# Recommendation tower: embedding lookup, three pairwise interaction layers and an MLP

A Trainium2 kernel in raw Bass, and a series of changes to it. Each change is traced through the code, then its result is given.

The kernel handles 512 samples as 16 chunks of 32. The pool engine gathers embedding rows into `emb`, and the sync engine writes them to `scratch` and reads them back as `x_still` and as shifted windows in the three slots of `x_rot`. The vector engine multiplies windows by `x_near` (`x_still` for chunk 0), `h[0]` or `h[1]`; the tensor engine sums the products into `y[0]`, `y[1]` and `y[2]`, directly or through high and low parts that the scalar, pool and vector engines prepare. The scalar engine applies the bias and relu, hands half of a layer to the next through `h` and keeps the rest in `kept`, which the vector engine reduces into `feat` for the final MLP. Step `s` runs layer index 0 of chunk `s`, the first interaction of chunk `s + 1` and layer index 1 of chunk `s - 1`, and counting semaphores order every exchange between engines.

## The inputs

The reference program's inputs, by name, type and shape:

~~~text
dense_ctx: float32 [512, 16]
ids: int32 [512, 32]
tbl_0: float32 [12500, 16]
tbl_1: float32 [1000, 16]
tbl_2: float32 [12500, 16]
tbl_3: float32 [1250, 16]
tbl_4: float32 [1000, 16]
tbl_5: float32 [125000, 16]
tbl_6: float32 [1000, 16]
tbl_7: float32 [12500, 16]
tbl_8: float32 [125000, 16]
tbl_9: float32 [12500, 16]
tbl_10: float32 [1000, 16]
tbl_11: float32 [12500, 16]
tbl_12: float32 [1000, 16]
tbl_13: float32 [1250, 16]
tbl_14: float32 [1000, 16]
tbl_15: float32 [1250, 16]
tbl_16: float32 [1250, 16]
tbl_17: float32 [1250, 16]
tbl_18: float32 [1000, 16]
tbl_19: float32 [12500, 16]
tbl_20: float32 [125000, 16]
tbl_21: float32 [1000, 16]
tbl_22: float32 [1250, 16]
tbl_23: float32 [12500, 16]
tbl_24: float32 [12500, 16]
tbl_25: float32 [125000, 16]
tbl_26: float32 [125000, 16]
tbl_27: float32 [1000, 16]
tbl_28: float32 [125000, 16]
tbl_29: float32 [12500, 16]
tbl_30: float32 [12500, 16]
tbl_31: float32 [12500, 16]
W_top1: float32 [272, 512]
b_top1: float32 [512]
W_top2: float32 [512, 256]
b_top2: float32 [256]
W_top3: float32 [256, 1]
L0_rec_W0: float32 [128, 1024]
L0_rec_b0: float32 [128]
L0_rec_W1: float32 [128, 2048]
L0_rec_b1: float32 [128]
L0_rec_W2: float32 [128, 2048]
L0_rec_b2: float32 [128]
~~~

## The kernel

This version passes the check below.

~~~python
from contextlib import ExitStack
import numpy as np
import concourse.bass as bass
from concourse import mybir
F32 = mybir.dt.float32
F32R = mybir.dt.float32r
I32 = mybir.dt.int32
ALU = mybir.AluOpType
ACT = mybir.ActivationFunctionType
AX = mybir.AxisListType
P = 128
B, F, E = 512, 32, 16
O = 128
G = O // 2
D = 16
N1, N2 = 512, 256
Q = P // F
C = 512
BC = C // E
JC = BC // Q
CHUNKS = B // BC
S0 = [0, 8, 1, 9]
T = F * G // P
T0 = 4
TD, QD = 4, 1
REPS = 3
GT = 2
NG = T // GT
NG0 = T0 // GT + 1
KINDS = ["SPSDSSDP", "SPDSPSDS"]
USE = [[1, 0, 2, 3, 4, 7, 5, 6], [1, 2, 0, 3, 4, 6, 5, 7]]
ALL = [(layer, g) for layer in range(2) for g in range(NG)]
OF = {kind: [x for x in ALL if KINDS[x[0]][x[1]] == kind] for kind in "PSD"}
SPLIT = [x for x in ALL if x not in OF["P"]]
RING = {"P": 2,
        "rough S": 2,
        "rough D": 1,
        "parts S": 4,
        "parts D": 1}
assert all(sorted(order) == list(range(NG)) for order in USE)
assert all(len(OF[buf[-1]]) % n == 0 for buf, n in RING.items())
EARLY = 3
SLOTS = 3
STEPS = CHUNKS + 1
LAST_STEP = STEPS - 1
assert (STEPS - 5) % SLOTS == 0
LOTS = [(0, (CHUNKS - 2) * BC), ((CHUNKS - 2) * BC, B)]
LAST = LOTS[1][1] - LOTS[1][0]
MLP_AFTER = CHUNKS - 3
assert LOTS[0][1] == (MLP_AFTER + 1) * BC
def kind_of(layer, g):
    return KINDS[layer][g]
def slot(buf, layer, g):
    return OF[buf[-1]].index((layer, g)) % RING[buf]
def last_user(buf, s, edge, layer, g):
    same, ring = OF[buf[-1]], RING[buf]
    n = same.index((layer, g))
    while True:
        n -= ring
        back, (l, j) = -(n // len(same)), same[n % len(same)]
        if edge is None or edge == LAST_STEP:
            if not (edge and back == 0 and l == 0):
                return s - back - l, l, j
        elif edge - back < 0:
            return None
        elif edge - back - l >= 0:
            return s - back - l, l, j
def made(c, layer, g):
    return NG * c + g + 1
def used(c, layer, g):
    return NG * c + USE[layer].index(g) + 1
def high_done(c, layer, g):
    same = [j for l, j in SPLIT if l == layer]
    return len(same) * c + same.index(g) + 1
def low_done(c, layer, g):
    same = [j for l, j in OF[kind_of(layer, g)] if l == layer]
    return len(same) * c + same.index(g) + 1
def dlrm_tower(nc, ids, base, tables, dense, w0a, w0b, w0d, w_plain, w_split, cin_bias,
               top1, top1d, top2, bias2, top3, scratch, out):
    with ExitStack() as ctx:
        def sb(name, shape, dt=F32):
            return ctx.enter_context(nc.sbuf_tensor(name, shape, dt))
        def ps(name):
            return ctx.enter_context(nc.psum_tensor(name, [P, 512], F32))
        def sem(name):
            return ctx.enter_context(nc.semaphore(name))
        ids_sb = sb("ids_sb", [P, B // Q], I32)
        base_sb = sb("base_sb", [P, JC], I32)
        rows_sb = sb("rows_sb", [P, SLOTS, JC], I32)
        emb = sb("emb", [P, SLOTS, JC, E])
        x_still = sb("x_still", [P, C])
        x_rot = sb("x_rot", [P, SLOTS, T, C])
        prod0 = sb("prod0", [P, T0 + 1, C])
        prod = sb("prod", [P, RING["P"], GT, C])
        rough = sb("rough", [P, RING["rough S"], GT, C])
        high = {kind: sb(f"high_{kind}", [P, RING[f"parts {kind}"], GT, C], F32R) for kind in "SD"}
        low = {kind: sb(f"low_{kind}", [P, RING[f"parts {kind}"], GT, C], F32R) for kind in "SD"}
        w0_sb = sb("w0_sb", [P, T0, O])
        w0d_sb = sb("w0d_sb", [P, O])
        wp_sb = sb("wp_sb", [P, len(OF["P"]), GT, O])
        w_high = sb("w_high", [P, len(SPLIT), GT, O], F32R)
        w_low = sb("w_low", [P, len(SPLIT), GT, O], F32R)
        cb_sb = sb("cb_sb", [P, 3])
        kept = sb("kept", [P, 2, C])
        feat = sb("feat", [P, 2, B])
        top3_sb = sb("top3_sb", [P, N2 // P])
        b2_sb = sb("b2_sb", [P, N2 // P])
        before_x = x_rot[:, 2, T // 2:, :].rearrange("p t n -> p (t n)")
        w0t_sb = before_x[:, 0:T0 * O].rearrange("p (t o) -> p t o", o=O)
        w_stage = before_x[:, T0 * O:T0 * O + len(SPLIT) * GT * O]
        after_x = x_rot[:, MLP_AFTER % SLOTS, :, :].rearrange("p t n -> p (t n)")
        parts = {}
        for name, size in (("top1", 2 * N1), ("top1d", N1), ("top2", N1 // P * N2), ("dense", B),
                           ("hid1", N1 // P * LOTS[0][1]), ("hid2", N2 // P * LOTS[0][1]), ("y", B)):
            parts[name], after_x = after_x[:, 0:size], after_x[:, size:]
        top1_sb = parts["top1"].rearrange("p (k n) -> p k n", n=N1)
        top1d_sb = parts["top1d"][0:D + 1, :]
        top2_sb = parts["top2"].rearrange("p (k n) -> p k n", n=N2)
        dense_sb = parts["dense"][0:D + 1, :]
        hid1 = parts["hid1"].rearrange("p (n b) -> p n b", b=LOTS[0][1])
        hid2 = parts["hid2"].rearrange("p (n b) -> p n b", b=LOTS[0][1])
        y_sb = parts["y"][0:1, :]
        side = ctx.enter_context(nc.psum_tensor("side", [P, N1 // P, 512], F32))
        y = [side[:, 0, :], side[:, 1, :], ps("y2")]
        x_near = side[:, 2, :]
        h = [side[:, 3, :], ps("h1")]
        rough_d = ctx.enter_context(nc.psum_tensor("rough_d", [P, GT, C], F32))
        m = [x_near, y[0]]
        s_ids = sem("s_ids")
        s_rows = sem("s_rows")
        s_gather = [sem(f"s_gather{k}") for k in range(SLOTS)]
        s_store = sem("s_store")
        s_start = [sem("s_start0"), sem("s_start1")]
        s_x = [[sem(f"s_x{a}{b}") for b in range(2)] for a in range(SLOTS)]
        s_w0 = sem("s_w0")
        s_w0ready = sem("s_w0ready")
        s_wp = sem("s_wp")
        s_stage = sem("s_stage")
        s_whigh = sem("s_whigh")
        s_wlow = sem("s_wlow")
        s_cb = sem("s_cb")
        s_top = sem("s_top")
        s_made0 = sem("s_made0")
        s_used0 = sem("s_used0")
        s_made = [sem("s_made1"), sem("s_made2")]
        s_high = [sem("s_high1"), sem("s_high2")]
        s_low = {kind: [sem(f"s_low{kind}{n}") for n in (1, 2)] for kind in "SD"}
        s_used = [sem("s_used1"), sem("s_used2")]
        s_near = sem("s_near")
        s_h = [sem("s_h0"), sem("s_h1")]
        s_kept = [sem(f"s_kept{k}") for k in range(3)]
        s_feat = [sem(f"s_feat{k}") for k in range(3)]
        s_m1 = sem("s_m1")
        s_hid1 = sem("s_hid1")
        s_m2 = sem("s_m2")
        s_hid2 = sem("s_hid2")
        s_hid2b = sem("s_hid2b")
        s_m3 = sem("s_m3")
        s_ysb = sem("s_ysb")
        s_out = sem("s_out")
        block = ctx.enter_context(nc.Block())
        def over_steps(eng, step):
            for s in range(2):
                step(s, 0, s, s)
            with eng.Fori(0, (STEPS - 5) // SLOTS) as j:
                for s in range(2, 2 + SLOTS):
                    step(j * SLOTS + s, j + s // SLOTS, s % SLOTS, None)
            for s in range(STEPS - 3, STEPS):
                step(s, s // SLOTS, s % SLOTS, s)
        KEEP = [slice(0, G), slice(G, P), slice(0, P)]
        HAND = [slice(G, P), slice(0, G)]
        SHIFT16 = slice(F * QD, F * QD + F)
        def loads(i, k):
            return 16 * ((Q + 1) * (i + 1) - (k == 0))
        def still(c):
            v = scratch[c, 0:F, :]
            return bass.AP(v.tensor, v.offset, [[0, Q], [C, F], [1, C]])
        def windows(c, row, tiles):
            v = scratch[c, row:row + F, :]
            return bass.AP(v.tensor, v.offset, [[C, F], [2 * C, tiles], [1, C]])
        @block.sync
        def _(sp):
            sp.dma_start(ids_sb[:, :], ids).then_inc(s_ids, 16)
            sp.dma_start(base_sb[:, :], base).then_inc(s_ids, 16)
            sp.dma_start(w0_sb[:, :, :], w0a).then_inc(s_w0, 16)
            sp.dma_start(w0t_sb[:, :, :], w0b).then_inc(s_w0, 16)
            sp.dma_start(w0d_sb[SHIFT16, :], w0d).then_inc(s_w0, 16)
            sp.dma_start(cb_sb[:, :], cin_bias).then_inc(s_cb, 16)
            sp.dma_start(w_stage, w_split).then_inc(s_stage, 16)
            sp.dma_start(wp_sb[:, :, :, :], w_plain).then_inc(s_wp, 16)
            def store(c, i, k):
                sp.wait_ge(s_gather[k], 16 * JC * (i + 1))
                for rep in range(REPS):
                    sp.dma_start(scratch[c, F * rep:F * rep + F, :].rearrange("r (q n) -> q r n", q=Q),
                                 emb[:, k, :, :].rearrange("p j e -> p (j e)")).then_inc(s_store, 16)
                sp.wait_ge(s_store, 16 * REPS * (c + 1))
            def load(c, k, t0, t1, done):
                for q in range(Q):
                    sp.dma_start(x_rot[F * q:F * q + F, k, t0:t1, :],
                                 windows(c, S0[q] + 2 * t0, t1 - t0)).then_inc(done, 16)
            def fetch(c, i, k, half, prior):
                if half == 0:
                    sp.dma_start(x_still[:, :], still(c)).then_inc(s_x[k][0], 16)
                if prior:
                    sp.wait_ge(s_made[1], made(c - SLOTS, 1, (half + 1) * NG // 2 - 1))
                load(c, k, half * T // 2, (half + 1) * T // 2, s_x[k][half])
            store(0, 0, 0)
            sp.dma_start(x_still[:, :], still(0)).then_inc(s_start[0], 16)
            load(0, 0, 0, GT, s_start[0])
            load(0, 0, GT, T0 + 1, s_start[1])
            load(0, 0, T0 + 1, T // 2, s_x[0][0])
            fetch(0, 0, 0, 1, False)
            store(1, 0, 1)
            sp.wait_ge(s_made0, NG0)
            fetch(1, 0, 1, 0, False)
            fetch(1, 0, 1, 1, False)
            store(2, 0, 2)
            sp.wait_ge(s_near, 1)
            fetch(2, 0, 2, 0, False)
            sp.wait_ge(s_wlow, 1)
            fetch(2, 0, 2, 1, False)
            with sp.Fori(1, CHUNKS // SLOTS) as i:
                for k in range(SLOTS):
                    sp.wait_ge(s_near, i * SLOTS + k - 1)
                    store(i * SLOTS + k, i, k)
                    fetch(i * SLOTS + k, i, k, 0, True)
                    fetch(i * SLOTS + k, i, k, 1, True)
            for c in range(CHUNKS // SLOTS * SLOTS, CHUNKS):
                sp.wait_ge(s_near, c - 1)
                store(c, c // SLOTS, c % SLOTS)
                fetch(c, c // SLOTS, c % SLOTS, 0, True)
                fetch(c, c // SLOTS, c % SLOTS, 1, True)
            sp.wait_ge(s_made[1], NG * (MLP_AFTER + 1))
            for dst, src in ((top1_sb, top1.rearrange("(k p) n -> p k n", p=P)), (top1d_sb, top1d),
                             (top2_sb, top2.rearrange("(k p) n -> p k n", p=P)),
                             (top3_sb[:, :], top3), (b2_sb[:, :], bias2), (dense_sb, dense)):
                sp.dma_start(dst, src).then_inc(s_top, 16)
            sp.wait_ge(s_ysb, len(LOTS))
            sp.dma_start(out, y_sb).then_inc(s_out, 16)
            sp.wait_ge(s_out, 16)
        @block.gpsimd
        def _(pool):
            def number_rows(c, k, prior=True):
                if prior:
                    pool.wait_ge(s_store, 16 * REPS * (c - SLOTS + 1))
                nc.gpsimd.tensor_tensor(rows_sb[:, k, :], ids_sb[:, bass.ds(c * JC, JC)], base_sb[:, :],
                                        ALU.add).then_inc(s_rows, 1)
            def look_up(k):
                for j in range(JC):
                    nc.gpsimd.indirect_dma_start(
                        out=emb[:, k, j, :], out_offset=None, in_=tables,
                        in_offset=bass.IndirectOffsetOnAxis(ap=rows_sb[:, k, j:j + 1], axis=0),
                    ).then_inc(s_gather[k], 16)
            def take_low(c, layer, g):
                at = slot("parts S", layer, g)
                pool.wait_ge(s_high[layer], high_done(c, layer, g))
                nc.gpsimd.tensor_tensor(low["S"][:, at, :, :], rough[:, slot("rough S", layer, g), :, :],
                                        high["S"][:, at, :, :].bitcast(F32), ALU.subtract).then_inc(s_low["S"][layer], 1)
            def step(s, i, k, edge):
                ahead = edge is None or 0 < s < CHUNKS - 2
                k2 = (k + 2) % SLOTS
                if ahead:
                    number_rows(s + 2, k2)
                if edge != LAST_STEP:
                    s_groups = [g for l, g in OF["S"] if l == 0]
                    for g in s_groups:
                        if ahead and g == s_groups[-1]:
                            pool.wait_ge(s_rows, s + 3)
                        take_low(s, 0, g)
                if ahead:
                    look_up(k2)
                if edge != 0:
                    for g in [g for l, g in OF["S"] if l == 1]:
                        take_low(s - 1, 1, g)
            pool.wait_ge(s_ids, 32)
            for c in range(SLOTS):
                number_rows(c, c, False)
                pool.wait_ge(s_rows, c + 1)
                look_up(c)
            over_steps(pool, step)
        @block.vector
        def _(dve):
            dve.wait_ge(s_w0, 48)
            for part, tiles in ((slice(F, G), slice(0, 1)), (slice(G, P), slice(0, 1)), (slice(0, P), slice(1, T0))):
                nc.vector.tensor_tensor(w0_sb[part, tiles, :], w0_sb[part, tiles, :], w0t_sb[part, tiles, :],
                                        ALU.add).then_inc(s_w0ready, 1)
            dve.wait_ge(s_whigh, 1)
            nc.vector.tensor_tensor(w_low[:, :, :, :].rearrange("p k t o -> p (k t o)"), w_stage,
                                    w_high[:, :, :, :].rearrange("p k t o -> p (k t o)").bitcast(F32),
                                    ALU.subtract).then_inc(s_wlow, 1)
            def twice(v):
                return v.rearrange("p (a n) -> p a n", a=1).to_broadcast([P, GT, C])
            def layer0(c, k, first):
                near = x_still[:, :] if first else x_near[:, :]
                if not first:
                    dve.wait_ge(s_near, c)
                for g in range(NG0 - 1):
                    if first:
                        dve.wait_ge(s_start[g], 16 * (Q if g else Q + 1))
                    if not first:
                        dve.wait_ge(s_used0, NG0 * (c - 1) + g + 1)
                    nc.vector.tensor_tensor(prod0[:, GT * g:GT * g + GT, :], x_rot[:, k, GT * g:GT * g + GT, :],
                                            twice(near), ALU.mult).then_inc(s_made0, 1)
                if not first:
                    dve.wait_ge(s_used0, NG0 * c)
                nc.vector.tensor_tensor(prod0[SHIFT16, T0, :], x_rot[SHIFT16, k, TD, :], near[SHIFT16, :],
                                        ALU.mult).then_inc(s_made0, 1)
            def make(s, k, edge, layer, g):
                kind = kind_of(layer, g)
                buf = {"P": "P", "S": "rough S", "D": "rough D"}[kind]
                dst = {"P": prod, "S": rough}[kind][:, slot(buf, layer, g), :, :] if kind != "D" else rough_d[:, :, :]
                last = last_user(buf, s, edge, layer, g)
                if last and kind == "P":
                    dve.wait_ge(s_used[last[1]], used(*last))
                elif last:
                    dve.wait_ge(s_low[kind][last[1]], low_done(*last))
                nc.vector.tensor_tensor(dst, x_rot[:, (k - layer) % SLOTS, GT * g:GT * g + GT, :],
                                        twice(h[layer][:, :]), ALU.mult).then_inc(s_made[layer], 1)
            def take_low(c, layer, g):
                at = slot("parts D", layer, g)
                dve.wait_ge(s_high[layer], high_done(c, layer, g))
                nc.vector.tensor_tensor(low["D"][:, at, :, :], rough_d[:, :, :],
                                        high["D"][:, at, :, :].bitcast(F32), ALU.subtract).then_inc(s_low["D"][layer], 1)
            def sum_lanes(c, layer):
                part = KEEP[layer]
                dve.wait_ge(s_kept[layer], c + 1)
                nc.vector.tensor_reduce(feat[part, layer // 2, bass.ds(c * BC, BC)],
                                        kept[part, layer // 2, :].rearrange("p (b e) -> p b e", e=E),
                                        AX.X, ALU.add).then_inc(s_feat[layer], 1)
            def scores(lot):
                a, b = LOTS[lot]
                dve.wait_ge(s_m3, lot + 1)
                nc.vector.tensor_copy(y_sb[:, a:b], m[0][0:1, 0:b - a]).then_inc(s_ysb, 1)
            def step(s, i, k, edge):
                if edge != LAST_STEP:
                    dve.wait_ge(s_h[0], 2 * (s + 1))
                    if edge == 0:
                        dve.wait_ge(s_x[0][0], loads(0, 0))
                    for g in range(NG):
                        if g == NG // 2:
                            dve.wait_ge(s_x[k][1], 16 * Q * (i + 1))
                        make(s, k, edge, 0, g)
                        if g and kind_of(0, g - 1) == "D":
                            take_low(s, 0, g - 1)
                        if g == SUM2_AFTER and edge not in (0, 1):
                            sum_lanes(s - 2, 2)
                        if g == SUM0_AFTER:
                            sum_lanes(s, 0)
                if edge is None or s + 1 < CHUNKS:
                    layer0(s + 1, (k + 1) % SLOTS, False)
                if edge == 0:
                    sum_lanes(0, 1)
                    return
                dve.wait_ge(s_h[1], 2 * s)
                for g in range(NG):
                    make(s, k, edge, 1, g)
                    if g and kind_of(1, g - 1) == "D":
                        take_low(s - 1, 1, g - 1)
                    if g == SUM1_AFTER:
                        if edge != LAST_STEP:
                            sum_lanes(s, 1)
                        else:
                            sum_lanes(s - 2, 2)
                if edge == LAST_STEP:
                    scores(0)
                    sum_lanes(s - 1, 2)
            SUM2_AFTER, SUM0_AFTER, SUM1_AFTER = 6, 3, 2
            assert KINDS[0][-1] != "D" and KINDS[1][-1] != "D"
            layer0(0, 0, True)
            over_steps(dve, step)
            dve.wait_ge(s_m2, 2 * (N2 // P))
            nc.vector.tensor_scalar(hid2[:, 1, 0:LAST], m[1][:, 0:LAST], b2_sb[:, 1:2], 0.0,
                                    ALU.add, ALU.max).then_inc(s_hid2b, 1)
            scores(1)
        @block.scalar
        def _(act):
            act.wait_ge(s_stage, 16)
            nc.scalar.activation(w_high[:, :, :, :].rearrange("p k t o -> p (k t o)"), w_stage,
                                 ACT.Copy).then_inc(s_whigh, 1)
            act.wait_ge(s_cb, 16)
            def relu(dst, layer, part):
                return nc.scalar.activation(dst, y[layer][part, :], ACT.Relu, bias=cb_sb[part, layer:layer + 1])
            def hand_on(c, layer, first):
                if not first:
                    act.wait_ge(s_made[layer], NG * c)
                relu(h[layer][0:G, :], layer, HAND[layer]).then_inc(s_h[layer], 1)
                relu(h[layer][G:P, :], layer, HAND[layer]).then_inc(s_h[layer], 1)
            def keep(c, layer, first):
                if not first:
                    act.wait_ge(s_feat[layer], c)
                relu(kept[KEEP[layer], layer // 2, :], layer, KEEP[layer]).then_inc(s_kept[layer], 1)
            def layer0(c, first):
                act.wait_ge(s_used0, NG0 * (c + 1))
                hand_on(c, 0, first)
                keep(c, 0, first)
            def round_high(s, edge, layer, g):
                kind = kind_of(layer, g)
                last = last_user(f"parts {kind}", s, edge, layer, g)
                if last:
                    act.wait_ge(s_used[last[1]], used(*last))
                act.wait_ge(s_made[layer], made(s - layer, layer, g))
                src = rough[:, slot("rough S", layer, g), :, :] if kind == "S" else rough_d[:, :, :]
                nc.scalar.activation(high[kind][:, slot(f"parts {kind}", layer, g), :, :], src,
                                     ACT.Copy).then_inc(s_high[layer], 1)
            def bring_near(c, i, k):
                act.wait_ge(s_x[k][0], loads(i, k))
                act.wait_ge(s_made0, NG0 * c)
                nc.scalar.activation(x_near[:, :], x_still[:, :], ACT.Copy).then_inc(s_near, 1)
            def hidden1(n):
                act.wait_ge(s_m1, n + 1)
                nc.scalar.activation(hid1[:, n, :], m[n % 2][:, 0:LOTS[0][1]], ACT.Relu).then_inc(s_hid1, 1)
            def hidden2(lot, n):
                a, b = LOTS[lot]
                act.wait_ge(s_m2, N2 // P * lot + n + 1)
                nc.scalar.activation(hid2[:, n, 0:b - a], m[n][:, 0:b - a], ACT.Relu,
                                     bias=b2_sb[:, n:n + 1]).then_inc(s_hid2, 1)
            def step(s, i, k, edge):
                split1 = [g for l, g in SPLIT if l == 0]
                split2 = [g for l, g in SPLIT if l == 1]
                if edge != LAST_STEP:
                    for n, g in enumerate(split1[EARLY if edge not in (0, 1) else 0:]):
                        round_high(s, edge, 0, g)
                        if n == NEAR_AFTER + (edge == 0) and (edge is None or s + 1 < CHUNKS):
                            bring_near(s + 1, i + (k + 1) // SLOTS, (k + 1) % SLOTS)
                if edge == 0:
                    layer0(1, False)
                    act.wait_ge(s_used[0], NG)
                    hand_on(0, 1, True)
                    keep(0, 1, True)
                    return
                if edge != LAST_STEP:
                    act.wait_ge(s_used[0], NG * (s + 1))
                    keep(s, 1, False)
                if edge == LAST_STEP - 1:
                    act.wait_ge(s_top, 16 * 6)
                    hidden1(0)
                    hidden1(1)
                for n, g in enumerate(split2):
                    if n == LAYER0_AFTER and (edge is None or s + 1 < CHUNKS):
                        layer0(s + 1, False)
                    round_high(s, edge, 1, g)
                    if edge == LAST_STEP - 1 and n < 2:
                        hidden1(n + 2)
                    if edge == LAST_STEP and n < N2 // P:
                        hidden2(0, n)
                if edge != LAST_STEP:
                    hand_on(s, 1, False)
                    if edge != LAST_STEP - 1:
                        for g in split1[:EARLY]:
                            round_high(s + 1, None if edge is None else edge + 1, 0, g)
                act.wait_ge(s_used[1], NG * s)
                keep(s - 1, 2, edge == 1)
            NEAR_AFTER = 2
            LAYER0_AFTER = 3
            layer0(0, True)
            over_steps(act, step)
            act.wait_ge(s_m1, N1 // P + 1)
            nc.scalar.activation(hid1[:, :, 0:LAST], side[:, :, 0:LAST], ACT.Relu).then_inc(s_hid1, 1)
            hidden2(1, 0)
        @block.tensor
        def _(pe):
            def layer0(c, first):
                if not first:
                    pe.wait_ge(s_kept[0], c)
                for g in range(NG0 - 1):
                    pe.wait_ge(s_made0, NG0 * c + g + 1)
                    for t in range(GT * g, GT * g + GT):
                        mm = nc.tensor.matmul(y[0][:, :], w0_sb[:, t, :], prod0[:, t, :], start=t == 0, stop=False)
                    mm.then_inc(s_used0, 1)
                pe.wait_ge(s_made0, NG0 * (c + 1))
                nc.tensor.matmul(y[0][:, :], w0d_sb[SHIFT16, :], prod0[SHIFT16, T0, :],
                                 start=False, stop=True).then_inc(s_used0, 1)
            def layer(s, l, edge, between=None, at_group=None):
                total, c = y[l + 1][:, :], s - l
                if edge != l:
                    pe.wait_ge(s_kept[l + 1], c)
                    if l == 0:
                        pe.wait_ge(s_h[1], 2 * c)
                for n, g in enumerate(USE[l]):
                    if n == at_group:
                        between()
                    start, stop = n == 0, n == NG - 1
                    kind = kind_of(l, g)
                    if kind == "P":
                        pe.wait_ge(s_made[l], made(c, l, g))
                        for t in range(GT):
                            mm = nc.tensor.matmul(total, wp_sb[:, OF["P"].index((l, g)), t, :],
                                                  prod[:, slot("P", l, g), t, :],
                                                  start=start and t == 0, stop=stop and t == GT - 1)
                    else:
                        k, at = SPLIT.index((l, g)), slot(f"parts {kind}", l, g)
                        pe.wait_ge(s_low[kind][l], low_done(c, l, g))
                        for t in range(GT):
                            w_hi, w_lo = w_high[:, k, t, :], w_low[:, k, t, :]
                            hi, lo = high[kind][:, at, t, :], low[kind][:, at, t, :]
                            nc.tensor.matmul(total, w_hi, hi, start=start and t == 0, stop=False)
                            nc.tensor.matmul(total, w_hi, lo, start=False, stop=False)
                            mm = nc.tensor.matmul(total, w_lo, hi, start=False, stop=stop and t == GT - 1)
                    mm.then_inc(s_used[l], 1)
            def mlp1_first():
                rows = slice(*LOTS[0])
                pe.wait_ge(s_made0, NG0 * CHUNKS)
                pe.wait_ge(s_kept[0], CHUNKS)
                for k in range(3):
                    pe.wait_ge(s_feat[k], LOTS[0][1] // BC)
                for n in range(N1 // P):
                    if n >= 2:
                        pe.wait_ge(s_hid1, n - 1)
                    cols, total = slice(P * n, P * n + P), m[n % 2][:, rows]
                    nc.tensor.matmul(total, top1_sb[:, 0, cols], feat[:, 0, rows], start=True, stop=False)
                    nc.tensor.matmul(total, top1_sb[:, 1, cols], feat[:, 1, rows], start=False, stop=False)
                    nc.tensor.matmul(total, top1d_sb[:, cols], dense_sb[:, rows],
                                     start=False, stop=True).then_inc(s_m1, 1)
            def mlp1_last():
                rows = slice(*LOTS[1])
                pe.wait_ge(s_hid2, N2 // P)
                pe.wait_ge(s_ysb, 1)
                pe.wait_ge(s_made[0], NG * CHUNKS)
                for k in range(2):
                    pe.wait_ge(s_feat[k], CHUNKS)
                for n in range(N1 // P):
                    cols, total = slice(P * n, P * n + P), side[:, n, 0:LAST]
                    nc.tensor.matmul(total, top1_sb[:, 0, cols], feat[:, 0, rows], start=True, stop=False)
                    nc.tensor.matmul(total, top1d_sb[:, cols], dense_sb[:, rows], start=False, stop=False)
                pe.wait_ge(s_feat[2], CHUNKS)
                for n in range(N1 // P):
                    cols, total = slice(P * n, P * n + P), side[:, n, 0:LAST]
                    mm = nc.tensor.matmul(total, top1_sb[:, 1, cols], feat[:, 1, rows], start=False, stop=True)
                mm.then_inc(s_m1, 1)
            def mlp2(lot):
                a, b = LOTS[lot]
                for n in range(N2 // P):
                    for k in range(N1 // P):
                        if n == 0 or not lot:
                            pe.wait_ge(s_hid1, N1 // P + 1 if lot else k + 1 if n else N1 // P)
                        mm = nc.tensor.matmul(m[n][:, 0:b - a], top2_sb[:, k, P * n:P * n + P],
                                              hid1[:, k, 0:b - a], start=k == 0, stop=k == N1 // P - 1)
                    mm.then_inc(s_m2, 1)
            def mlp3(lot):
                a, b = LOTS[lot]
                pe.wait_ge(s_hid2, N2 // P + lot)
                if lot:
                    pe.wait_ge(s_hid2b, 1)
                for k in range(N2 // P):
                    mm = nc.tensor.matmul(m[0][0:1, 0:b - a], top3_sb[:, k:k + 1], hid2[:, k, 0:b - a],
                                          start=k == 0, stop=k == N2 // P - 1)
                mm.then_inc(s_m3, 1)
            def step(s, i, k, edge):
                if edge == 0:
                    layer(0, 0, 0, lambda: layer0(1, False), L0_WITHIN)
                elif edge != LAST_STEP:
                    layer(s, 0, edge)
                if edge is None or 0 < s < CHUNKS - 1:
                    layer0(s + 1, False)
                if edge == LAST_STEP - 1:
                    pe.wait_ge(s_top, 16 * 6)
                    mlp1_first()
                if edge == LAST_STEP:
                    mlp2(0)
                if edge != 0:
                    layer(s, 1, edge, lambda: mlp3(0), NG // 2 if edge == LAST_STEP else None)
            L0_WITHIN = 6
            pe.wait_ge(s_w0ready, 3)
            layer0(0, True)
            pe.wait_ge(s_wp, 16)
            pe.wait_ge(s_wlow, 1)
            over_steps(pe, step)
            mlp1_last()
            mlp2(1)
            mlp3(1)
def kernel(**inputs):
    import concourse.bacc as bacc
    from concourse.bass_utils import run_bass_kernel_spmd
    a = {k: np.asarray(v) for k, v in inputs.items()}
    tables = [a[f"tbl_{f}"] for f in range(F)]
    first_row = np.cumsum([0] + [t.shape[0] for t in tables[:-1]]).astype(np.int32)
    p = np.arange(P)
    shift = np.array(S0)[p // F][:, None] + 2 * np.arange(T)[None, :]
    f12 = (shift + (p % F)[:, None]) % F
    pair12 = f12 * G + (p % G)[:, None]
    r0 = (p % F)[:, None] + 0 * f12[:, :T0]
    w0 = a["L0_rec_W0"].T
    w1 = np.roll(a["L0_rec_W1"], G, axis=0).T
    b1 = np.roll(a["L0_rec_b1"], G)
    w12 = np.stack([w1[pair12], a["L0_rec_W2"].T[pair12]], axis=1).reshape(P, 2, NG, GT, O)
    arrays = {
        "ids": a["ids"].reshape(CHUNKS, Q, JC, F).transpose(1, 3, 0, 2).reshape(P, B // Q),
        "base": np.repeat(np.tile(first_row, Q)[:, None], JC, axis=1),
        "tables": np.concatenate(tables, axis=0),
        "dense": np.concatenate([a["dense_ctx"].T, np.ones((1, B), np.float32)]),
        "w0a": w0[r0 * F + f12[:, :T0]],
        "w0b": w0[f12[:, :T0] * F + r0],
        "w0d": w0[np.arange(F) * F + (np.arange(F) + F // 2) % F],
        "w_plain": np.stack([w12[:, layer, g] for layer, g in OF["P"]], axis=1),
        "w_split": np.stack([w12[:, layer, g] for layer, g in SPLIT], axis=1).reshape(P, -1),
        "cin_bias": np.stack([a["L0_rec_b0"], b1, a["L0_rec_b2"]], axis=1),
        "top1": a["W_top1"][:2 * P],
        "top1d": np.concatenate([a["W_top1"][2 * P:], a["b_top1"][None]]),
        "top2": a["W_top2"],
        "bias2": a["b_top2"].reshape(N2 // P, P).T,
        "top3": a["W_top3"].reshape(N2 // P, P).T,
    }
    nc = bacc.Bacc("TRN2", target_bir_lowering=False, num_devices=1)
    feeds, args = {}, []
    for name, v in arrays.items():
        v = np.ascontiguousarray(v)
        feeds[f"in_{name}"] = v
        args.append(nc.dram_tensor(f"in_{name}", v.shape, mybir.dt.from_np(v.dtype), kind="ExternalInput").ap())
    args.append(nc.dram_tensor("scratch", (CHUNKS, REPS * F, C), F32, kind="Internal").ap())
    args.append(nc.dram_tensor("out_y", (1, B), F32, kind="ExternalOutput").ap())
    dlrm_tower(nc, *args)
    r = run_bass_kernel_spmd(nc, [feeds], core_ids=[0])
    return r.results[0]["out_y"].reshape(B, 1)
~~~

## The check

Each version is built for the chip and then run in the instruction-level simulator with its race detector on. The run must end, and the outputs must be finite and agree with the reference within bounds. A version can fail by a data race (a PSUM bank conflict among them), a semaphore race, a deadlock, NaN or inf, wrong values, a read of memory that it has not written, or a refusal by the build. The simulator fills memory that was never written with NaN and refuses most reads of bytes that still belong to an earlier tile.

## Change 1, to the kernel above

~~~diff
--- before.py
+++ after.py
@@ -546,11 +546,9 @@
                                           start=k == 0, stop=k == N2 // P - 1)
                 mm.then_inc(s_m3, 1)
             def step(s, i, k, edge):
-                if edge == 0:
-                    layer(0, 0, 0, lambda: layer0(1, False), L0_WITHIN)
-                elif edge != LAST_STEP:
+                if edge != LAST_STEP:
                     layer(s, 0, edge)
-                if edge is None or 0 < s < CHUNKS - 1:
+                if edge is None or s + 1 < CHUNKS:
                     layer0(s + 1, False)
                 if edge == LAST_STEP - 1:
                     pe.wait_ge(s_top, 16 * 6)
~~~

In step 0 the tensor engine now runs `layer0(1, False)` after all groups of `layer(0, 0, 0)` instead of partway through them. Two things are to be checked: whether the scalar engine's wait on `s_used0` in its own `layer0(1, False)`, placed ahead of its wait on `s_used[0]`, is still reached, and whether `y[0]` is rewritten only after `hand_on` and `keep` of chunk 0 have read it.

Scalar step 0 issues all six `round_high` calls and `bring_near` for chunk 1 before `layer0(1, False)`, whose first wait is `s_used0` >= 6. With `edge` 0, the tensor engine's `layer(0, 0, 0)` skips its `s_kept[1]` and `s_h[1]` waits and needs only `s_made[0]` and `s_low`, which `make` and the `take_low` functions raise with no scalar work later than those six calls. `round_high` of group 6 waits for `s_used[0]` >= 4, supplied by groups 1, 0, 2 and 3, the first four in `USE[0]`. The layer ends, and the tensor engine's `layer0(1, False)` then needs `s_kept[0]` >= 1 and `s_made0` up to 6, which the vector engine makes once `s_near` is 1 and `s_used0` is 3. `s_used0` reaches 6.

The first matmul into `y[0]` follows `s_kept[0]` >= 1, raised by `keep(0, 0, True)`. Both `hand_on` reads precede `s_h[0]` >= 2, on which the vector engine waits before any `make`; the tensor engine has already waited for `s_made[0]` >= 2 in group 1. Every read of chunk 0's total is finished before the rewrite.

Verdict: it passes the check.

Result: the version passed the check.

## Change 2, to the kernel above

~~~diff
--- before.py
+++ after.py
@@ -420,13 +420,13 @@
                 if edge != LAST_STEP:
                     for n, g in enumerate(split1[EARLY if edge not in (0, 1) else 0:]):
                         round_high(s, edge, 0, g)
-                        if n == NEAR_AFTER + (edge == 0) and (edge is None or s + 1 < CHUNKS):
+                        if n == NEAR_AFTER and (edge is None or s + 1 < CHUNKS):
                             bring_near(s + 1, i + (k + 1) // SLOTS, (k + 1) % SLOTS)
                 if edge == 0:
-                    layer0(1, False)
                     act.wait_ge(s_used[0], NG)
                     hand_on(0, 1, True)
                     keep(0, 1, True)
+                    layer0(1, False)
                     return
                 if edge != LAST_STEP:
                     act.wait_ge(s_used[0], NG * (s + 1))
~~~

In step 0 the scalar engine runs `bring_near` one group earlier and `layer0(1, False)` after `hand_on(0, 1, True)` and `keep(0, 1, True)`. Two things are to be checked: whether `s_used[0]` reaches `NG`, with the tensor engine's `layer0(1, False)` inside that layer, without anything the scalar engine issues later, and whether `bring_near`'s waits on `s_x[1][0]` and `s_made0` complete without the remaining `round_high` calls.

The tensor engine calls `layer0(1, False)` at `L0_WITHIN` = 6, before groups 5 and 6. That call needs `s_kept[0]` >= 1 from `keep(0, 0, True)` and `s_made0` up to 6. The vector engine makes these after its eight `make` calls and after `take_low` of group 6, which needs `s_high[0]` >= 6, and once `s_near` is 1. `round_high` of group 6 needs `s_used[0]` >= 4, the fourth group in `USE[0]`. The six `round_high` calls and `bring_near` all stand before `act.wait_ge(s_used[0], NG)`, so the count reaches 8 without the moved call. That call then finds `s_used0` = 6, `s_made[0]` = 8 and `s_feat[0]` = 1.

`bring_near` now follows group 3, with groups 4, 5 and 6 still to round. It waits for `s_x[1][0]` >= 80 and `s_made0` >= 3. The first comes from `fetch(1, 0, 1, 0, False)`, behind `store(1, 0, 1)`, whose gather is in the pool prologue, and behind `s_made0` >= 3. The vector engine's `layer0(0, 0, True)` gives that 3 before any step starts, so no remaining `round_high` is involved.

Verdict: it passes the check.

Result: the version passed the check.

## Change 3, on top of change 1

~~~diff
--- before.py
+++ after.py
@@ -200,6 +200,8 @@
                                  windows(c, S0[q] + 2 * t0, t1 - t0)).then_inc(done, 16)
             def fetch(c, i, k, half, prior):
                 if half == 0:
+                    if prior:
+                        sp.wait_ge(s_near, c - 1)
                     sp.dma_start(x_still[:, :], still(c)).then_inc(s_x[k][0], 16)
                 if prior:
                     sp.wait_ge(s_made[1], made(c - SLOTS, 1, (half + 1) * NG // 2 - 1))
@@ -221,12 +223,10 @@
             fetch(2, 0, 2, 1, False)
             with sp.Fori(1, CHUNKS // SLOTS) as i:
                 for k in range(SLOTS):
-                    sp.wait_ge(s_near, i * SLOTS + k - 1)
                     store(i * SLOTS + k, i, k)
                     fetch(i * SLOTS + k, i, k, 0, True)
                     fetch(i * SLOTS + k, i, k, 1, True)
             for c in range(CHUNKS // SLOTS * SLOTS, CHUNKS):
-                sp.wait_ge(s_near, c - 1)
                 store(c, c // SLOTS, c % SLOTS)
                 fetch(c, c // SLOTS, c % SLOTS, 0, True)
                 fetch(c, c // SLOTS, c % SLOTS, 1, True)
@@ -240,7 +240,7 @@
             sp.wait_ge(s_out, 16)
         @block.gpsimd
         def _(pool):
-            def number_rows(c, k, prior=True):
+            def number_rows(c, k, prior):
                 if prior:
                     pool.wait_ge(s_store, 16 * REPS * (c - SLOTS + 1))
                 nc.gpsimd.tensor_tensor(rows_sb[:, k, :], ids_sb[:, bass.ds(c * JC, JC)], base_sb[:, :],
@@ -257,10 +257,10 @@
                 nc.gpsimd.tensor_tensor(low["S"][:, at, :, :], rough[:, slot("rough S", layer, g), :, :],
                                         high["S"][:, at, :, :].bitcast(F32), ALU.subtract).then_inc(s_low["S"][layer], 1)
             def step(s, i, k, edge):
-                ahead = edge is None or 0 < s < CHUNKS - 2
+                ahead = edge is None or s + 2 < CHUNKS
                 k2 = (k + 2) % SLOTS
                 if ahead:
-                    number_rows(s + 2, k2)
+                    number_rows(s + 2, k2, edge is None or s + 2 >= SLOTS)
                 if edge != LAST_STEP:
                     s_groups = [g for l, g in OF["S"] if l == 0]
                     for g in s_groups:
@@ -273,7 +273,7 @@
                     for g in [g for l, g in OF["S"] if l == 1]:
                         take_low(s - 1, 1, g)
             pool.wait_ge(s_ids, 32)
-            for c in range(SLOTS):
+            for c in range(2):
                 number_rows(c, c, False)
                 pool.wait_ge(s_rows, c + 1)
                 look_up(c)
@@ -420,13 +420,13 @@
                 if edge != LAST_STEP:
                     for n, g in enumerate(split1[EARLY if edge not in (0, 1) else 0:]):
                         round_high(s, edge, 0, g)
-                        if n == NEAR_AFTER + (edge == 0) and (edge is None or s + 1 < CHUNKS):
+                        if n == NEAR_AFTER and (edge is None or s + 1 < CHUNKS):
                             bring_near(s + 1, i + (k + 1) // SLOTS, (k + 1) % SLOTS)
                 if edge == 0:
-                    layer0(1, False)
                     act.wait_ge(s_used[0], NG)
                     hand_on(0, 1, True)
                     keep(0, 1, True)
+                    layer0(1, False)
                     return
                 if edge != LAST_STEP:
                     act.wait_ge(s_used[0], NG * (s + 1))
@@ -470,14 +470,14 @@
                 pe.wait_ge(s_made0, NG0 * (c + 1))
                 nc.tensor.matmul(y[0][:, :], w0d_sb[SHIFT16, :], prod0[SHIFT16, T0, :],
                                  start=False, stop=True).then_inc(s_used0, 1)
-            def layer(s, l, edge, between=None, at_group=None):
+            def layer(s, l, edge, between=None):
                 total, c = y[l + 1][:, :], s - l
                 if edge != l:
                     pe.wait_ge(s_kept[l + 1], c)
                     if l == 0:
                         pe.wait_ge(s_h[1], 2 * c)
                 for n, g in enumerate(USE[l]):
-                    if n == at_group:
+                    if between and n == NG // 2:
                         between()
                     start, stop = n == 0, n == NG - 1
                     kind = kind_of(l, g)
@@ -556,8 +556,9 @@
                 if edge == LAST_STEP:
                     mlp2(0)
                 if edge != 0:
-                    layer(s, 1, edge, lambda: mlp3(0), NG // 2 if edge == LAST_STEP else None)
-            L0_WITHIN = 6
+                    layer(s, 1, edge, between=mlp3_first if edge == LAST_STEP else None)
+            def mlp3_first():
+                mlp3(0)
             pe.wait_ge(s_w0ready, 3)
             layer0(0, True)
             pe.wait_ge(s_wp, 16)
~~~

The `s_near` wait moves from before `store` into `fetch`, chunk 2's lookup moves into pool step 0, scalar step 0 is reordered, and `layer`'s callback is simplified. Two things are to be checked: whether chunk 2's gather can be issued after step 0's `take_low` calls without a circular wait, and whether every `x_still` load still follows the last read of the previous chunk.

Pool step 0 calls `number_rows(2, 2, False)`, takes groups 0, 2, 4 and 5, then calls `look_up(2)`; `s_rows` is 3, the `s + 3` it waits for. `store(2, 0, 2)` waits for `s_gather[2]` >= 128, so later sync work hangs on those `take_low` calls. They need `s_high[0]` >= 5. `bring_near` of chunk 1 stands before groups 4 and 5 and needs `s_x[1][0]` >= 80 from `fetch(1, 0, 1, 0, False)`, which is ahead of `store(2, 0, 2)`. Chunk 1's gather is in the prologue, so no circle forms.

Chunk 1's `x_still` load follows `s_made0` >= 3, the vector engine's three direct reads. Chunk 2's follows `s_near` >= 1. From chunk 3 on, `fetch` waits for `c - 1`, the increment of `bring_near` for chunk `c - 1`, its only reader. `store` touches `emb` and `scratch` alone.

In scalar step 0, `s_used[0]` >= 8 needs nothing that stands after the six `round_high` calls; the tensor engine's `layer0(1, False)` then brings `s_used0` to 6. `between` still fires at n = 4, in the last step only.

Verdict: it passes the check.

Result: the version passed the check.

## Change 4, on top of change 3

~~~diff
--- before.py
+++ after.py
@@ -474,8 +474,6 @@
                 total, c = y[l + 1][:, :], s - l
                 if edge != l:
                     pe.wait_ge(s_kept[l + 1], c)
-                    if l == 0:
-                        pe.wait_ge(s_h[1], 2 * c)
                 for n, g in enumerate(USE[l]):
                     if between and n == NG // 2:
                         between()
~~~

The tensor engine's `layer` no longer waits on `s_h[1]` before it starts a new layer-0 total in `y[1]`. Two things are to be checked: whether the wait on `s_kept[1]` implies that both `hand_on` reads of `y[1]` for the previous chunk are finished, and whether the `s_made[0]` wait of the first group in `USE[0]` orders its matmul after those reads.

`hand_on(c, 1, first)` reads `y[1][0:G, :]` twice, and `keep(c, 1, first)` raises `s_kept[1]`. In step 0 `hand_on` stands first, so `s_kept[1]` >= 1 covers both reads of chunk 0. In steps 1 to 14 the order is reversed: `keep(s, 1, False)` directly follows the `s_used[0]` wait, while `hand_on(s, 1, False)` stands behind six layer-1 `round_high` calls and `layer0(s + 1, False)`. In tensor step 2, `s_kept[1]` >= 2 says nothing about chunk 1's `hand_on`.

The first group in `USE[0]` is 1, kind P, waiting for `s_made[0]` >= 18. The vector engine gets there through `s_h[0]` >= 6, `s_low["S"][1]` >= 3 and `s_used[1]` >= 1, all raised by work ahead of `hand_on(1, 1, False)`. The tensor engine's own step 1 reaches back to `round_high` of layer-1 group 7, the instruction just before it. So the `start` matmul writes all 128 partitions of bank 1 of `side` with the reads of partitions 0 to 63 still open. The Trainium skill's page "PSUM — Partial Sum Buffer" gives this pairing as a bank collision with wrong data.

Verdict: it fails with a data race.

Result: the version failed with a data race.

~~~text
PsumBankConflict: PSUM bank conflict (core 0): PE WRITE(side) and the earlier Activation READ(side) both use PSUM bank 1, partitions 0-31, and nothing orders them: the earlier instruction is Activation instruction #36 and engine PE is only synchronized with Activation instructions through #34. Two engines may not access one 2048-byte PSUM bank within the same 32-partition quadrant at the same time, reads included and whether or not their bytes overlap (here partitions 0-63 on Activation and 0-127 on PE): the bank is one single-ported RAM per partition and the hardware does not arbitrate. On trn2 the NEFF runs to completion and NRT reports TRAINIUM_NC_ERROR_TYPE_PSUM_COLLISION (NRT_EXEC_COMPLETED_WITH_ERR, code 1004), a colliding read can return corrupted data and a colliding Activation or DVE write is mostly dropped; measured for every pairing of a PE write, an Activation read or write and a DVE read or write in one block, clean across quadrants and across banks. Order the two with a semaphore wait, or put them on different banks. (neuron-cc's scheduler fences such pairs, in a pass concourse does not run; Tile serializes the accesses to each PSUM bank.)
[cut]
~~~

## Change 5, on top of change 3

~~~diff
--- before.py
+++ after.py
@@ -200,8 +200,6 @@
                                  windows(c, S0[q] + 2 * t0, t1 - t0)).then_inc(done, 16)
             def fetch(c, i, k, half, prior):
                 if half == 0:
-                    if prior:
-                        sp.wait_ge(s_near, c - 1)
                     sp.dma_start(x_still[:, :], still(c)).then_inc(s_x[k][0], 16)
                 if prior:
                     sp.wait_ge(s_made[1], made(c - SLOTS, 1, (half + 1) * NG // 2 - 1))
@@ -223,10 +221,12 @@
             fetch(2, 0, 2, 1, False)
             with sp.Fori(1, CHUNKS // SLOTS) as i:
                 for k in range(SLOTS):
+                    sp.wait_ge(s_near, i * SLOTS + k - 1)
                     store(i * SLOTS + k, i, k)
                     fetch(i * SLOTS + k, i, k, 0, True)
                     fetch(i * SLOTS + k, i, k, 1, True)
             for c in range(CHUNKS // SLOTS * SLOTS, CHUNKS):
+                sp.wait_ge(s_near, c - 1)
                 store(c, c // SLOTS, c % SLOTS)
                 fetch(c, c // SLOTS, c % SLOTS, 0, True)
                 fetch(c, c // SLOTS, c % SLOTS, 1, True)
~~~

The sync engine's wait on `s_near` moves out of `fetch` and back in front of `store`, in both the loop and the tail. Two things are to be checked: whether `s_near` can reach `c - 1` without `store(c)` having been issued, and whether the earlier wait still orders each `x_still` load after `bring_near` has read the previous chunk.

Ahead of `store` for chunk c the sync engine waits for `s_near` >= c - 1, raised by `bring_near` of chunk c - 1 in scalar step c - 2. That call needs `s_x[k][0]` from `fetch` of chunk c - 1, earlier in the same sync stream, and `s_made0` >= 3(c - 1), made by the vector engine in step c - 3. The `round_high` calls before it work on chunk c - 2, already fetched. Pool step c - 2 begins with `number_rows` for chunk c, whose wait `s_store` >= 48(c - 2) covers stores 0 to c - 3. Nothing here needs `store` of chunk c.

Wait, store and `x_still` load stand in that order on one sequencer. The Trainium skill's page "DMA: Bandwidth & Descriptors" states that a semaphore wait happens on the issuing sequencer before dispatch. `s_near` is attached to the activation that reads `x_still`, so the load follows that read. The loop covers chunks 3 to 14 with waits of 2 to 13, and the tail covers chunk 15 with 14. Chunks 1 and 2 keep `s_made0` >= 3 and `s_near` >= 1.

Verdict: it passes the check.

Result: the version passed the check.

## Change 6, to the kernel above

~~~diff
--- before.py
+++ after.py
@@ -221,7 +221,6 @@
             fetch(2, 0, 2, 1, False)
             with sp.Fori(1, CHUNKS // SLOTS) as i:
                 for k in range(SLOTS):
-                    sp.wait_ge(s_near, i * SLOTS + k - 1)
                     store(i * SLOTS + k, i, k)
                     fetch(i * SLOTS + k, i, k, 0, True)
                     fetch(i * SLOTS + k, i, k, 1, True)
~~~

The sync engine's loop no longer waits on `s_near` before `store` and `fetch`; the tail keeps its wait. Two things are to be checked: whether some other wait orders `bring_near`'s read of `x_still` for chunk `c - 1` before the load of `still(c)`, and whether the `s_gather` wait in `store`, through the pool engine's `take_low`, implies that this `bring_near` has finished.

`fetch` loads `x_still` for chunk c directly after `store`. What precedes that load in the loop is the `s_gather[k]` wait, the `s_store` wait and, from the previous pass, `s_made[1]` >= 8(c - 3). For c = 4 that last count is 8, reached in vector step 1. `bring_near` of chunk 3 runs in scalar step 2, so only the gather can speak for it.

Chunk 4's `look_up` is in pool step 2, behind `take_low(2, 0, 5)`, which waits for `s_high[0]` >= 6 * 2 + 5 = 17, that is `round_high` of group 5. Scalar step 2 issues groups 4, 5, 6 (`split1[EARLY:]`) and calls `bring_near` at n = 2, after group 6. Group 6 and the copy both lie beyond what the gather proves. Chunk 3 is still ordered, because step 1 starts from group 0 and its `bring_near` comes after group 3, before group 5. At chunk 4 the load of `still(4)` can overwrite `x_still` while the scalar engine copies chunk 3 into `x_near`.

Verdict: it fails with a data race.

Result: the version failed with a data race.

~~~text
RaceCondition: Single-core race (core 0)
WRITE(x_still) without proper synchronization with prior op READ(x_still) which is Activation instruction #44, but this WRITE is only synchronized with Activation instructions through #42. The current op is SDMA packets on HWDGE queue of SP (qSPDynamicHW) engines 0,1,2,3 (#67 on engine 0).
Prior Instruction I-1543 : ACT Activation wait:S[s_made0]>=R[Activation_tmp_1540] out=[dt.float32@side_set+1024:[[2048, 128], [1, 512]]] in=[dt.float32@x_still_set:[[512, 128], [1, 512]], 0, 1, 0] func=ActivationFunctionType.Copy  update:S[s_near]++1
[cut]
~~~

## Change 7, on top of change 3

~~~diff
--- before.py
+++ after.py
@@ -200,8 +200,6 @@
                                  windows(c, S0[q] + 2 * t0, t1 - t0)).then_inc(done, 16)
             def fetch(c, i, k, half, prior):
                 if half == 0:
-                    if prior:
-                        sp.wait_ge(s_near, c - 1)
                     sp.dma_start(x_still[:, :], still(c)).then_inc(s_x[k][0], 16)
                 if prior:
                     sp.wait_ge(s_made[1], made(c - SLOTS, 1, (half + 1) * NG // 2 - 1))
@@ -223,10 +221,12 @@
             fetch(2, 0, 2, 1, False)
             with sp.Fori(1, CHUNKS // SLOTS) as i:
                 for k in range(SLOTS):
+                    sp.wait_ge(s_near, i * SLOTS + k - 1)
                     store(i * SLOTS + k, i, k)
                     fetch(i * SLOTS + k, i, k, 0, True)
                     fetch(i * SLOTS + k, i, k, 1, True)
             for c in range(CHUNKS // SLOTS * SLOTS, CHUNKS):
+                sp.wait_ge(s_near, c - 1)
                 store(c, c // SLOTS, c % SLOTS)
                 fetch(c, c // SLOTS, c % SLOTS, 0, True)
                 fetch(c, c // SLOTS, c % SLOTS, 1, True)
@@ -273,7 +273,7 @@
                     for g in [g for l, g in OF["S"] if l == 1]:
                         take_low(s - 1, 1, g)
             pool.wait_ge(s_ids, 32)
-            for c in range(2):
+            for c in range(SLOTS):
                 number_rows(c, c, False)
                 pool.wait_ge(s_rows, c + 1)
                 look_up(c)
~~~

The `s_near` wait returns to before `store`, and the pool prologue covers `SLOTS` chunks instead of two, with `step` unchanged. Two things are to be checked: whether chunk 2 is numbered and looked up exactly once, so that `s_rows` and `s_gather[2]` match their waits, and whether slot 2 of `rows_sb` and `emb` is written only after its earlier readers finish.

The pool prologue now runs c = 0, 1, 2: it numbers chunk 2 into slot 2, waits for `s_rows` >= 3 and issues eight gathers with `look_up(2)`. In `step`, `ahead` is true for s = 0, since 0 + 2 < 16, so chunk 2 is numbered and looked up a second time. `s_rows` stands at 4 where step 0 waits for 3, and `s_gather[2]` totals 256 after chunk 2. `store(5, 1, 2)` waits for exactly 16 * 8 * 2 = 256, so it passes before chunk 5's gathers land.

The eight prologue gathers read `rows_sb[:, 2, j:j + 1]`, and only `s_gather[2]` tells that they are done. The next pool work is `number_rows(2, 2, False)` in step 0. Its `prior` is false, because 0 + 2 >= 3 does not hold, so it issues the write of `rows_sb[:, 2, :]` with no wait at all. The gathers can still be reading those indices. The rewritten sums equal the old ones, so this overlap alone spoils no value, yet it is unordered and is met long before the miscounted `s_gather[2]` lets chunk 5 through.

Verdict: it fails with a data race.

Result: the version failed with a data race.

~~~text
RaceCondition: Single-core race (core 0)
WRITE(rows_sb) without proper synchronization with prior op READ(rows_sb) that updates s_gather2 to 16, but this WRITE only waited on s_gather2 >= 0.
Prior Instruction I-419 :  PL DMACopy out=[dt.float32@emb_set+256:[[384, 128], [1, 16]]] in=[dt.float32@in_tables_set:[[16, 904000], [1, 16]], dt.int32@rows_sb_set+16:[[24, 128], [1, 1]], R[Pool_last_index_417]] queue=qPoolDynamic mode=Copy oob_is_err=True cce_op=AluOpType.bypass single_packet=False ant_dge_precooked=False  update:S[s_gather2]+=16
Current Instruction I-441 :  PL TensorTensor out=[dt.int32@rows_sb_set+16:[[24, 128], [1, 8]]] in=[dt.int32@ids_sb_set+16:[[128, 128], [1, 8]], dt.int32@base_sb_set:[[8, 128], [1, 8]]] op=AluOpType.add  update:S[s_rows]++1
~~~
